# A change to a kernel

A Trainium2 kernel in raw Bass for eight cores. Each change is traced through the code before it is run; then its result is given, and at the end why.

## The inputs

From the reference program:

~~~python
kernel_name = 'mk_vit_tower_d1_tok_img2048_r4_9c4b92'
~~~

The reference program's inputs, by name, type and shape, before any split over the cores:

~~~text
x: float32 [16, 192, 64, 2]
L0_tok_log_dt: float32 [192]
L0_tok_B_ri: float32 [192, 64, 2]
L0_tok_inv_A_real: float32 [192, 64]
L0_tok_A_imag: float32 [192, 64]
L0_attn_qk_w: float32 [512, 512]
L0_attn_vg_w: float32 [1024, 512]
L0_attn_o_w: float32 [512, 512]
L0_attn_a_w: float32 [16, 512]
L0_attn_b_w: float32 [16, 512]
L0_attn_b_bias: float32 [16]
L0_attn_beta_bias: float32 [16]
L0_attn_A_log: float32 [16]
L0_attn_dt_bias: float32 [16]
L0_attn_q_conv_w: float32 [256, 1, 4]
L0_attn_k_conv_w: float32 [256, 1, 4]
L0_attn_v_conv_w: float32 [512, 1, 4]
L0_ffn_gate_up_packed: int32 [2816, 64]
L0_ffn_gate_up_scales: float16 [4, 2816]
L0_ffn_down_packed: int32 [512, 176]
L0_ffn_down_scales: float16 [11, 512]
~~~

## The kernel

This version passes the check below. Parts that the changes do not touch are left out, as marked.

~~~python
import math
from contextlib import ExitStack
import concourse.bass as bass
from concourse import mybir
F32 = mybir.dt.float32
F16 = mybir.dt.float16
F8 = mybir.dt.float8e4
I32 = mybir.dt.int32
ALU = mybir.AluOpType
ACT = mybir.ActivationFunctionType
X = mybir.AxisListType.X
CORES = 8
P = 128
B = 2
T = 192
C = 512
N = 64
H, DK, DV = 16, 16, 32
TC = P // B
NCH = T // TC
SUB = 16
NS = TC // SUB
HH, H8 = 2, 8
U = B * HH
KC = C // P
TAPS = 4
HIST = TAPS - 1
NM = 8
FF = 1408
KF = FF // P
DOWN_FIRST = 6
FG = 2 * FF
NA, NB = 16, 32
HT = T // 2
TP = 16
PC = TC // (2 * TP)
R_POWERS = ((1, 2), (2, 4), (3, 8), (4, 16))
L_POWERS = ((5, 1), (6, 2), (7, 4), (8, 8))
DVE_LEFTS = (1,)
SAMPLES = U * NS
PAIR, COLS = 2 * SUB, 3 * 2 * SUB
# ... lines 42 to 54 left out
UP_PIECES = 4
# ... lines 56 to 75 left out
def program(nc, ins, out):
    ctx = ExitStack()
    def sb(name, shape, dt=F32):
        return ctx.enter_context(nc.sbuf_tensor(name, shape, dt))
    def sem(name):
        return ctx.enter_context(nc.semaphore(name))
    def dram(name, shape):
        return nc.dram_tensor(name, shape, F32, kind="Internal").ap()
    with ctx:
        names = {"ident": P, "pairs": 2, "by_head": SPAN, "by_row": 4 * SPAN, "lower": 2 * SUB * SUB, "taps": NM * TAPS, "pair_bias": 3}
        consts = sb("consts", [P, sum(names.values())])
        ident, pairs, by_head, by_row, lower, taps, pair_bias = (
            consts[:, a - w:a] for a, w in ((sum(list(names.values())[:n + 1]), w) for n, w in enumerate(names.values())))
# ... lines 89 to 91 left out
        shift = sb("shift", [P, 2], I32)
        decay_rate = sb("decay_rate", [P, 1])
        wqkv, wg, wo = sb("wqkv", [P, KC, 2 * C]), sb("wg", [P, KC, C]), sb("wo", [P, KC, C])
        wab = sb("wab", [P, KC, 2 * H])
        wgu, wdn = sb("wgu", [P, KC, FG]), sb("wdn", [P, KF, C])
        work = sb("work", [P, KF * P + 4 * P + KC * P])
        hid = work[:, 0:KF * P].rearrange("p (m r) -> p m r", r=P)
        sg = work[:, KF * P:(KF + 4) * P].rearrange("p (k n) -> p k n", k=2)
# ... lines 100 to 107 stand in the diff
        stat = sb("stat", [P, NCH, 2, 16])
        cb, cv = sb("cb", [P, NM, B, HIST + TC]), sb("cv", [P, NM, P])
        ee, yy = sb("ee", [P, C]), sb("yy", [P, C])
        gate = sb("gate", [P, KC, P])
        arena = sb("arena", [P, SAMPLES * COLS + SAMPLES * 2 * PAIR])
        tpk = arena[:, 0:SAMPLES * COLS].rearrange("p (n x) -> p n x", x=COLS)
        kksb = arena[:, SAMPLES * COLS:].rearrange("p (n x) -> p n x", x=2 * PAIR)
        kq = sb("kq", [P, 2, SAMPLES, 2, PAIR])
        kt = sb("kt", [P, SAMPLES, PAIR])
        vt, vsb = sb("vt", [P, SAMPLES, DV]), sb("vsb", [P, 2, SAMPLES, DV])
        zz = sb("zz", [P, 2, SAMPLES, 2 * PAIR])
        kkp, zp = sb("kkp", [P, SUB, PAIR]), sb("zp", [P, 4, SUB])
        inv, inv_t = sb("inv", [P, 2, SUB]), sb("inv_t", [P, 2, SUB])
        mask_q = sb("mask_q", [P, SUB, SUB])
        gw = sb("gw", [P, 12, SUB])
        gp = sb("gp", [P, 2, 2 * SUB])
        dec = sb("dec", [P, SUB, SUB])
        am, tm = sb("am", [P, 17 * SUB]), sb("tm", [P, 17 * SUB])
        xm, prod = sb("xm", [P, 64]), ee
        zsb = am[0:2 * H, 0:P]
        pz = sb("pz", [P, SUB, PZ])
        pzh = sb("pzh", [P, 2, SAMPLES, PZ])
        state, carry, rr = sb("state", [P, U, DV]), sb("carry", [P, 3, U, DV]), sb("rr", [P, U, DV])
        osb, norms = sb("osb", [P, SAMPLES, DV]), sb("norms", [P, 3, SAMPLES])
# ... lines 132 to 135 left out
        xri = arena[:, 2120:2120 + 4 * HT].rearrange("p (r t b) -> p r t b", r=2, b=B)
        flat = wdn[:].rearrange("p k n -> p (k n)")
        def cut(q):
            k = q % 2
            if q < UP_PIECES:
                width, nib = UPW, flat[:, 3 * UPW + k * UPW:3 * UPW + (k + 1) * UPW]
# ... lines 142 to 148 stand in the diff
        ps = ctx.enter_context(nc.psum_tensor("ps", [P, 8, 512], F32))
        hd = dram("h_scratch", (NCH, TC, NA, B, NB))
        kkd = dram("kk_scratch", (NCH, SAMPLES, H8 // 2, SUB, 2, PAIR))
        pzd = dram("pz_scratch", (NCH, P, SUB, PZ))
        block = ctx.enter_context(nc.Block())
        def sems(prefix, names):
            return [sem(prefix + n) for n in names.split()]
# ... lines 156 to 162 stand in the diff
        l_sq, l_sum, l_in = sems("l_", "sq sum in")
        k_bd, k_gram, k_sb, k_out, k_in, k_t = sems("k_", "bd gram sb out in t")
        v_sb = sem("v_sb")
        p_z, p_e, p_one, p_ln, p_dif, p_dec, p_mask, p_pz, p_out, p_in = sems("p_", "z e one ln dif dec mask pz out in")
        r_sol, r_key, r_z, r_zp, r_ks, r_r, r_zk, r_s, r_o = sems("r_", "sol key z zp ks r zk s o")
        o_sq, o_on, o_g, o_att, o_res = sems("o_", "sq on g att res")
        f_xn, f_xTp, f_xT, f_gu, f_sg, f_hid, f_y, f_sy, f_res, f_out = sems("f_", "xn xTp xT gu sg hid y sy res out")
        dve_done, pool_done = sem("dve_done"), sem("pool_done")
        N_CONST = 2
        def sp_order(made, fetch, load, evacuate, pairwise, invert, samplewise, down):
# ... lines 173 to 176 left out
            made(0)
            fetch(0)
            evacuate(0)
# ... lines 180 to 183 left out
            made(1)
            invert(0)
            samplewise(0)
            fetch(1)
            load(4)
            evacuate(1)
            pairwise(1)
            made(2)
            fetch(2)
            invert(1)
            samplewise(1)
            evacuate(2)
# ... lines 196 to 198 left out
            down(0)
            down(1)
            down(2)
        def dve_order(rights, lefts, codes, normalise, take, decays, growth, spans, masks, flip, invert, start, resid, renew, output, gated, attend, hidden, down):
# ... lines 203 to 207 left out
            normalise(0)
            codes(1)
            rights(2)
            take(0, 0)
            decays(0)
            rights(3)
            growth(0)
            flip(0)
            spans(0)
            masks(0)
            take(0, 1)
            rights(4)
            invert(0)
            codes(6)
            codes(2)
            resid(0, 0)
            start(0)
            normalise(1)
            rights(5)
            renew(0, 0)
            resid(0, 1)
            renew(0, 1)
            resid(0, 2)
            renew(0, 2)
            resid(0, 3)
            renew(0, 3)
            codes(7)
            output(0)
            gated(0)
            decays(1)
            take(1, 0)
            growth(1)
            attend(0)
            codes(3)
            spans(1)
# ... lines 243 to 249 left out
            take(1, 1)
            hidden(0, 4)
            start(1)
            normalise(2)
            resid(1, 0)
# ... lines 255 to 257 left out
            resid(1, 1)
            take(2, 0)
            renew(1, 1)
            resid(1, 2)
# ... lines 262 to 281 left out
            resid(2, 1)
            renew(2, 1)
            hidden(1, 3)
            resid(2, 2)
            renew(2, 2)
            resid(2, 3)
            renew(2, 3)
            output(2)
# ... lines 290 to 292 left out
            attend(2)
            hidden(2, 0)
            hidden(2, 1)
            down(1)
# ... lines 297 to 300 left out
            down(2)
        def pool_order(lefts, codes):
# ... lines 303 to 307 left out
            lefts(3)
            codes(6)
            lefts(4)
            lefts(5)
            codes(2)
# ... lines 313 to 321 stand in the diff
            fetch(0)
            normalise(0)
# ... lines 324 to 330 stand in the diff
            take(0, 1)
            decays(0)
            growth(0)
            half(2)
            sums(0)
# ... lines 336 to 345 stand in the diff
            start(0, 0)
            start(0, 1)
            half(4)
# ... lines 349 to 355 stand in the diff
            take(1, 1)
            act_qk(1)
            growth(1)
            expand(1)
            opened(1)
            attend(0)
            evacuate(1, 0)
            half(5)
            rotate(0)
            evacuate(1, 1)
            sums(1)
            spans(1)
# ... lines 368 to 372 left out
            act_v(1)
            solve(1)
            hidden(0, 5)
            start(1, 0)
            normalise(2)
            start(1, 1)
            turn(2)
            gates(2)
            take(2, 0)
            spread(2)
            act_qk(2)
            take(2, 1)
            expand(2)
            sums(2)
# ... lines 387 to 392 left out
            down(0)
            attend(1)
            rotate(1)
            hidden(1, 0)
            opened(2)
            hidden(1, 1)
            act_v(2)
            solve(2)
# ... lines 401 to 404 left out
            output(2)
            hidden(1, 4)
            hidden(1, 5)
            attend(2)
            rotate(2)
            down(1)
# ... lines 411 to 416 left out
            down(2)
        def pe_order(tok, normalise, project, ab, spread, opened, sums, gram, start, keys, parts, attend, rotate, hidden, down_first, down, warm):
            tok(0)
            tok(1)
            normalise(0)
            project(0, 0)
            ab(0)
            spread(0)
            project(0, 1)
            tok(2)
            keys(0, 0)
            sums(0)
            opened(0)
            gram(0)
            tok(3)
            start(0, 0)
            start(0, 1)
            tok(4)
            normalise(1)
            parts(0, 0)
            keys(0, 1)
            parts(0, 1)
            ab(1)
            keys(0, 2)
            parts(0, 2)
            keys(0, 3)
            parts(0, 3)
            project(1, 0)
            spread(1)
            project(1, 1)
            tok(5)
            attend(0)
            sums(1)
            opened(1)
            gram(1)
            rotate(0)
            hidden(0, 0)
            hidden(0, 1)
            keys(1, 0)
# ... lines 456 to 461 left out
            normalise(2)
# ... lines 463 to 465 left out
            keys(1, 1)
            spread(2)
# ... lines 468 to 488 left out
            keys(2, 1)
            parts(2, 1)
            keys(2, 2)
            parts(2, 2)
            hidden(1, 4)
            keys(2, 3)
# ... lines 495 to 497 left out
            attend(2)
            down(1)
            rotate(2)
# ... lines 501 to 507 left out
            down(2)
        def counted(order, names):
            before, passed = {}, dict.fromkeys(names, 0)
            def noting(name):
                def piece(*at_):
                    before[(name, *at_)] = dict(passed)
                    passed[name] += 1
                return piece
# ... lines 516 to 522 stand in the diff
            scale = cut(q)[1]
            if q < UP_PIECES:
                sides = lambda a: a.rearrange("p (a n) -> p a n", a=2)
                return [(sides(wgu[:, k, :])[:, :, q * UP_HALF:(q + 1) * UP_HALF], sides(value[:, k:4 * UPW:4]), sides(scale)) for k in range(KC)]
            if q == UP_PIECES:
                odd = cut(q)[0].bitcast(F8)
                return [(wdn[:, k, :], (odd if k % 2 else value)[:, k // 2:4 * C:4], scale) for k in range(DOWN_TILES)]
            return [(wdn[:, DOWN_TILES + q - UP_PIECES - 1, :], value[:, 3:4 * C:4], scale)]
        def decoded_before(engine, q):
            passed = DECODE[:DECODE.index(q) + 1]
            engine.wait_ge(dve_decoded, sum(DVE_TILES[p] for p in passed))
            engine.wait_ge(pool_decoded, sum(POOL_TILES[p] for p in passed))
        def sample(g, b, s):
            return (g * B + b) * NS + s
        def by_sample(a):
            return a.rearrange("p (g n h i) -> p g h n i", g=HH, h=2, i=SUB)
        def token_rows(g):
            return hsb[32 * g:32 * g + NA * B, :].rearrange("p (q l) -> p q l", l=NB)
        def token_major(c, b):
            return htok[b * TC:(b + 1) * TC, c, :].rearrange("t (a l) -> t a l", l=NB)
        units = [(g, b) for g in range(HH) for b in range(B)]
        quads = [slice(PAIR * k, PAIR * (k + 1)) for k in range(P // PAIR)]
        def conv_rows(m):
            if m < 4:
                return cv[:, m, :].rearrange("p (b t) -> p b t", b=B), lambda a: a
            there = by_sample(cv[:, 4:8, :].rearrange("p m r -> p (m r)"))[:, (m - 4) // 2, (m - 4) % 2]
            return there.rearrange("p (b s) i -> p b s i", b=B), lambda a: a.rearrange("p b (s i) -> p b s i", i=SUB)
# ... lines 550 to 554 left out
        def _(sp):
# ... lines 556 to 559 left out
            for dst, name in ((wqkv, "wqkv"), (wg, "wg"), (wo, "wo")):
                sp.dma_start(dst[:], ins[name].rearrange("(k p) n -> p k n", p=P)).then_inc(weights_in, 16)
            sp.dma_start(wab[:], ins["wab"].rearrange("(k p) n -> p k n", p=P)).then_inc(weights_in, 16)
            def load_codes(q):
# ... lines 564 to 567 left out
                if q < UP_PIECES:
                    cols = slice(q * UPW, (q + 1) * UPW)
                    for half in range(2):
                        sp.dma_start(words_[half * N:(half + 1) * N], ins["gup"][:, cols]).then_inc(code_in[q], 16)
# ... lines 572 to 574 left out
                elif q == UP_PIECES:
                    sp.wait_ge(a_h, NCH * PC)
                    sp.dma_start(words_[:, 0:C], ins["dnp"][0:P, :]).then_inc(code_in[q], 16)
                    for g in range(8):
                        sp.dma_start(scale[g * 16:g * 16 + 16, 0:C], ins["dns"][g:g + 1, :].to_broadcast([16, C])).then_inc(code_in[q], 16)
                else:
                    y = q - UP_PIECES - 1
                    rest = ins["dnp"][P + 16 * y:P + 16 * y + 16, :]
                    sp.dma_start(words_[:, 0:C], rest.unsqueeze(1).to_broadcast([16, 8, C])).then_inc(code_in[q], 16)
                    sp.dma_start(scale[:, 0:C], ins["dns"][8 + y:9 + y, :].to_broadcast([P, C])).then_inc(code_in[q], 16)
            def made(c):
                sp.wait_ge(a_hsb, 2 * c + 2)
                for g in range(4 if c else 2):
                    sp.dma_start(hd[c, g::4].rearrange("q a b l -> (a b) q l"), token_rows(g)).then_inc(a_hout, 16)
            def fetch(c):
                sp.wait_ge(a_hout, 16 * 4 * (c + 1))
                for b in range(B if c else 1):
                    sp.dma_start(token_major(c, b), hd[c, :, :, b, :]).then_inc(a_hin, 16)
            def evacuate(c):
                sp.wait_ge(k_sb, HH * (c + 1))
                for k, rows_ in enumerate(quads):
                    dst = kkd[c, :, k].rearrange("n j h x -> j n (h x)")
                    sp.dma_start(dst, kksb[rows_.start:rows_.start + SUB]).then_inc(k_out, 16)
# ... lines 598 to 605 left out
            def samplewise(c):
# ... lines 607 to 609 left out
                src = pzd[c].rearrange("(n h) i x -> (h i) n x", h=H8)
                sp.dma_start(pzh[:, c % 2], src).then_inc(p_in, 16)
            def down(c):
                sp.wait_ge(f_res, c + 1)
                for b in range(B):
                    sp.dma_start(out[b, c * TC:(c + 1) * TC, :], htok[b * TC:(b + 1) * TC, c, :]).then_inc(f_out, 16)
            sp_order(made, fetch, load_codes, evacuate, pairwise, invert, samplewise, down)
            sp.wait_ge(a_hout, 16 * 4 * NCH)
# ... lines 618 to 621 left out
        def _(dve):
            count = [0]
            def go(i):
                count[0] += 1
                i.then_inc(dve_done, 1)
            def settle():
                dve.wait_ge(dve_done, count[0])
# ... lines 629 to 638 stand in the diff
            k, r, bits = expw[0], expw[1], expw[2].bitcast(I32)
            def behind(n):
                dve.wait_ge(dve_done, count[0] - n)
                return dve
            halves_ = slice(0, HT), slice(HT, 2 * HT + 1)
# ... lines 644 to 711 left out
            def squares(k):
                lo, im = power_at(k), imaginary_at(k)
                both = powers[:, lo:im + 1:im - lo, :]
                dve.wait_ge(a_pow, k) if k else None
                go(behind(1).tensor_tensor(sq2, both, both, ALU.mult))
                dve.scalar_tensor_tensor(powers[:, imaginary_at(k + 1), :], powers[:, lo, :], 2.0, powers[:, im, :], ALU.mult, ALU.mult).then_inc(a_pow, 1)
# ... lines 718 to 748 left out
            fr4, fi4 = (a.unsqueeze(1).unsqueeze(3).to_broadcast([P, 2, HT, B]) for a in (fr, fi))
            x1, x2 = (arena[:, k * 4 * HT:(k + 1) * 4 * HT].rearrange("p (r t b) -> p r t b", r=2, b=B) for k in (0, 2))
# ... lines 751 to 755 left out
            dve.wait_ge(a_pow, 8)
            settle()
            dve.tensor_tensor(first[:, 0], x1[:, 0], x2[:, 0], ALU.subtract).then_inc(a_first, 1)
            dve.scalar_tensor_tensor(first[:, 1], x1[:, 1], -1.0, x2[:, 1], ALU.mult, ALU.subtract).then_inc(a_first, 1)
            dve.wait_ge(const_in, 16 * N_CONST)
            settle()
            dve.wait_ge(a_first, 2)
            dve.tensor_tensor(pair_bias[:, 1:2], pair_bias[:, 1:2], pair_bias[:, 2:3], ALU.add).then_inc(dve_set, 1)
# ... lines 764 to 770 stand in the diff
                    at_ = power_at(k)
                    full = [P, 2, TP, m]
                    old, new = right[:, :, :, 0:m], right[:, :, :, m:2 * m]
                    cross = ee[:, 0:2 * TP * m].rearrange("p (r t j) -> p r t j", r=2, j=m)
                    go(dve.tensor_tensor(new, old, powers[:, at_, cols].unsqueeze(1).unsqueeze(3).to_broadcast(full), ALU.mult))
                    step(dve.tensor_tensor(cross, right[:, ::-1, :, 0:m], powers[:, at_ + 1:at_ + 3, cols].unsqueeze(3).to_broadcast(full), ALU.mult))
                    last = dve.tensor_tensor(new, new, cross, ALU.add)
# ... lines 778 to 785 stand in the diff
                    full = [P, 2, TP, w]
                    old, new = left[:, :, :, 0:w], left[:, :, :, w:2 * w]
                    cross = ee[:, 0:2 * TP * w].rearrange("p (r t j) -> p r t j", r=2, j=w)
                    go(dve.tensor_tensor(new, old, powers[:, at_, cols].unsqueeze(1).unsqueeze(3).to_broadcast(full), ALU.mult))
                    step(dve.tensor_tensor(cross, left[:, ::-1, :, 0:w], powers[:, at_ + 1:at_ + 3, cols].unsqueeze(3).to_broadcast(full), ALU.mult))
                    last = dve.tensor_tensor(new, new, cross, ALU.add)
                    last.then_inc(a_left, 1) if k == 8 else step(last)
            def codes(q):
                src, _, nib, _ = cut(q)
                dve.wait_ge(code_in[q], 16 * CODE_LOADS[q])
                if q in UNPACK_AFTER:
                    decoded_before(dve, UNPACK_AFTER[q])
                def unpacking(part, spare):
# ... lines 799 to 805 stand in the diff
                    unpacking(src, spare).then_inc(unpacked, 1)
                else:
                    by = shift[:, 0:1] if q < UP_PIECES else shift[:, 1:2]
                    step(dve.tensor_scalar(nib, src, by, HIGH_NIBBLES, ALU.logical_shift_left, ALU.bitwise_and))
                    unpacking(nib, src).then_inc(unpacked, 1)
                dve.wait_ge(unpacked, DECODE.index(q) + 1)
                for tile, value, scale in coded(q)[POOL_TILES[q]:]:
                    dve.tensor_tensor(tile, value, scale, ALU.mult).then_inc(dve_decoded, 1)
            def rsqrt(y, v, t, by_row=False):
                step(dve.tensor_scalar(y.bitcast(I32), v.bitcast(I32), -0.5, RSQRT_BITS, ALU.mult, ALU.add))
# ... lines 816 to 824 left out
            def norm(c, w, src):
                st = stat[:, c, w]
                step(dve.bn_stats(st[:, 0:6], src))
# ... lines 828 to 835 left out
            def normalise(c):
                dve.wait_ge(a_hin, 16 * B * (c + 1))
                norm(c, 0, htok[:, c, :])
            def take(c, half):
                dve.wait_ge(b_tap, NM * c + 4 * half + 4)
                ms = range(4 * half, 4 * half + 4)
                for q in range(1, TAPS):
                    for m in ms:
                        there, like = conv_rows(m)
                        i = dve.scalar_tensor_tensor(there, like(cb[:, m, :, q:q + TC]), taps[:, m, q:q + 1], there, ALU.mult, ALU.add)
                        i.then_inc(b_conv, 1) if half == 0 and (q, m) == (TAPS - 1, ms[-1]) else go(i)
# ... lines 847 to 850 left out
                dve.wait_ge(b_vadd if half else b_conv, c + 1)
                dve.tensor_copy(cb[:, ms[0]:ms[-1] + 1, :, 0:HIST], cb[:, ms[0]:ms[-1] + 1, :, TC:TC + HIST]).then_inc(b_vhist if half else b_hist, 1)
            full = [P, SUB, SUB]
            def decays(c):
# ... lines 855 to 859 left out
            def growth(c):
# ... lines 861 to 866 left out
            def spans(c):
# ... lines 868 to 895 left out
            def invert(c):
# ... lines 897 to 903 left out
                turn = xm[:, 0:8].rearrange("p (g i) -> p g i", i=2)
# ... lines 905 to 933 left out
            def resid(c, s):
                n = NS * c + s
                here, by_unit, grown_k, _, decay = unit_parts(c, s)
                dve.wait_ge(p_in, 16 * (c + 1))
                dve.wait_ge(r_ks, n + 1)
                step(dve.tensor_tensor(carry[:, 0], by_unit(ps[:, 7, 0:P]), grown_k, ALU.mult))
                dve.wait_ge(v_sb, c + 1)
                dve.tensor_tensor(rr[:], carry[:, 0], vsb[:, c % 2, here, :], ALU.subtract).then_inc(r_r, 1)
                dve.wait_ge(r_s, n)
                step(dve.tensor_tensor(carry[:, 1], state[:], decay, ALU.mult))
            def renew(c, s):
# ... lines 945 to 947 left out
                dve.tensor_tensor(state[:], carry[:, 1], by_unit(ps[:, 3, 0:P]), ALU.subtract).then_inc(r_s, 1)
                step(dve.tensor_tensor(carry[:, 2], by_unit(ps[:, 3, P:2 * P]), grown_q, ALU.mult))
                dve.wait_ge(o_on, c)
                dve.tensor_tensor(osb[:, here, :], carry[:, 2], by_unit(ps[:, 3, 2 * P:3 * P]), ALU.subtract).then_inc(r_o, 1)
            def output(c):
                total, root, spare = norms[:, 0], norms[:, 1], norms[:, 2]
# ... lines 954 to 956 left out
                rsqrt(root, total, spare)
                step(dve.tensor_tensor(osb[:], osb[:], root.unsqueeze(2).to_broadcast([P, SAMPLES, DV]), ALU.mult))
                dve.transpose(yy[:], osb[:].rearrange("p n v -> p (n v)")).then_inc(o_on, 1)
            def gated(c):
# ... lines 961 to 965 left out
                for g in range(HH):
                    there, opened = (a[:, 2 * g:2 * g + 2, :].rearrange("p h (n i) -> p h n i", i=SUB) for a in (of, gate))
                    i = dve.tensor_tensor(there, by_sample(yy[:])[:, g], opened, ALU.mult)
                i.then_inc(o_g, 1)
            def attend(c):
                dve.wait_ge(o_att, c + 1)
                dve.tensor_tensor(htok[:, c, :], htok[:, c, :], ps[:, OUT_BANK[c], :], ALU.add).then_inc(o_res, 1)
                dve.wait_ge(o_res, c + 1)
                norm(c, 1, htok[:, c, :])
            def hidden(c, j):
# ... lines 976 to 979 left out
                dve.tensor_tensor(hid[:, m:m + w, :].rearrange("p m r -> p (m r)"), sg[:, n % 2, 0:w * P], ps[:, 4 + n % 2, 2 * P:(2 + w) * P], ALU.mult).then_inc(f_hid, 1)
            def down(c):
                st = stat[:, c, 1]
                dve.wait_ge(f_sy, c + 1)
                step(dve.tensor_scalar(st[:, 12:13], st[:, 12:13], 1.0 / C, EPS_Y / FP8_SCALE ** 4, ALU.mult, ALU.add))
                rsqrt(st[:, 13:14], st[:, 12:13], st[:, 14:15], True)
                dve.scalar_tensor_tensor(htok[:, c, :], ps[:, 6, :], st[:, 13:14], htok[:, c, :], ALU.mult, ALU.add).then_inc(f_res, 1)
# ... lines 987 to 993 stand in the diff
                i.then_inc(pool_done, 1)
            def settle():
                pool.wait_ge(pool_done, count[0])
            def step(i):
                go(i)
                settle()
            def lefts(i):
                cols = slice(i * TP, (i + 1) * TP)
# ... lines 1002 to 1008 stand in the diff
                    full = [P, 2, TP, w]
                    old, new = left[:, :, :, 0:w], left[:, :, :, w:2 * w]
                    real = powers[:, at_, cols].unsqueeze(1).unsqueeze(3).to_broadcast(full)
                    sides = powers[:, at_ + 1:at_ + 3, cols].unsqueeze(3).to_broadcast(full)
                    go(pool.tensor_tensor(new, old, real, ALU.mult))
                    if m < NA // 2:
                        cross = left_t[:].rearrange("p t a -> p (t a)")[:, 0:2 * TP * w].rearrange("p (r t j) -> p r t j", r=2, j=w)
                        step(pool.tensor_tensor(cross, left[:, ::-1, :, 0:w], sides, ALU.mult))
# ... lines 1017 to 1021 left out
                    pool.tensor_tensor(new[:, 1], new[:, 1], left_t[:], ALU.add).then_inc(a_left, 1)
            def codes(q):
                pool.wait_ge(unpacked, DECODE.index(q) + 1)
                if q == UP_PIECES:
# ... lines 1026 to 1030 left out
        def _(act):
            act.dma_start(cc[:, 0:3, :], ins["coef"]).then_inc(set_in, 16)
            act.wait_ge(sin_in, 1)
            act.activation(cc[:, 6:8, :], cc[:, 6:8, :], ACT.Sin).then_inc(sin_out, 1)
            act.wait_ge(a_pow, 4)
            act.activation(powers[:, 3:13:3, :], powers[:, 4:14:3, :], ACT.Copy, scale=-1.0).then_inc(a_neg, 1)
# ... lines 1037 to 1055 stand in the diff
                    act.dma_start(hd[c, g::4].rearrange("q a b l -> (a b) q l"), token_rows(g)).then_inc(a_hout, 16)
            def fetch(c):
                act.wait_ge(a_hout, 16 * 4 * (c + 1))
                act.dma_start(token_major(c, 1), hd[c, :, :, 1, :]).then_inc(a_hin, 16)
            def rows_used(*piece):
                n = before_act[piece]
                act.wait_ge(b_xTp, n["normalise"])
                act.wait_ge(l_sum, n["act_qk"])
                act.wait_ge(f_xTp, n["attend"])
                act.wait_ge(f_sy, n["down"])
            def normalise(c):
                st = stat[:, c, 0]
                act.wait_ge(n_scale, before_dve["normalise", c]["normalise"] + before_dve["normalise", c]["attend"] + 1)
                rows_used("normalise", c)
                act.activation(xn[:], htok[:, c, :], ACT.Identity, scale=st[:, 9:10], bias=st[:, 11:12]).then_inc(b_xn, 1)
            def turn(c):
# ... lines 1072 to 1075 left out
                act.activation(xT[:].rearrange("p k r -> p (k r)"), ps[:, 4, :], ACT.Copy).then_inc(b_xT, 1)
            def taken(c, half):
                ms = slice(4 * half, 4 * half + 4)
                act.wait_ge(b_qkv, 2 * c + half + 1)
                act.activation(cb[:, ms, :, HIST:], ps[:, 5 - half, :].rearrange("p (m b t) -> p m b t", m=4, b=B), ACT.Copy).then_inc(b_cb, 1)
                act.wait_ge(b_cb, 2 * c + half + 1)
                for m in range(4 * half, 4 * half + 4):
                    there, like = conv_rows(m)
                    act.activation(there, like(cb[:, m, :, 0:TC]), ACT.Copy, scale=taps[:, m, 0:1]).then_inc(b_tap, 1)
            def take(c, half):
                if half == 0:
# ... lines 1087 to 1094 left out
            def act_qk(c):
# ... lines 1096 to 1100 left out
            def expand(c):
# ... lines 1102 to 1104 left out
                for which in (1, 0):
                    src = cv[:, 2 * which:2 * which + 2, :].rearrange("p g (n i) -> p g n i", i=SUB)
                    for h in range(2):
                        dst = kq[:, c % 2, :, which, h * SUB:(h + 1) * SUB].rearrange("p (g n) i -> p g n i", g=HH)
                        act.activation(dst, src, ACT.Copy, scale=pairs[:, h:h + 1]).then_inc(k_bd, 1)
            def solve(c):
                act.wait_ge(p_in, 16 * (c + 1))
                act.wait_ge(r_z, HH * c)
                for h in range(2):
                    dst = tpk[:, :, 0:2 * PAIR].rearrange("p n (z x) -> p n z x", z=2)[:, :, :, h * SUB:(h + 1) * SUB]
                    src = pzh[:, c % 2, :, 0:2 * SUB].rearrange("p n (z x) -> p n z x", z=2)
                    act.activation(dst, src, ACT.Copy, scale=pairs[:, h:h + 1]).then_inc(r_sol, 1)
            def sums(c):
                act.wait_ge(l_sum, c + 1)
                act.wait_ge(p_mask, c)
                act.activation(zp[:, 2:4, :], ps[:, 5, 0:2 * SUB].rearrange("p (z i) -> p z i", z=2)[:, ::-1], ACT.Copy).then_inc(l_in, 1)
            def gates(c):
                act.wait_ge(b_ab, c + 1)
                act.wait_ge(p_pz, c)
                act.activation(zsb, ps[0:2 * H, 6, 0:P], ACT.Copy).then_inc(b_zsb, 1)
            def spread(c):
                act.wait_ge(b_zp, c + 1)
                act.wait_ge(p_z, c)
                act.activation(zp[:, 0:2, :], ps[:, 6, P:P + 2 * SUB].rearrange("p (z i) -> p z i", z=2), ACT.Copy).then_inc(b_zin, 1)
            def act_v(c):
                act.wait_ge(b_vadd, c + 1)
                if c >= 2:
                    act.wait_ge(r_r, NS * (c - 1))
                act.activation(vsb[:, c % 2], vt[:], ACT.Silu).then_inc(v_sb, 1)
            def opened(c):
                act.wait_ge(b_gp, c + 1)
                act.wait_ge(o_g, c)
                act.activation(gate[:].rearrange("p m r -> p (m r)"), ps[:, 6, :], ACT.Silu).then_inc(b_gate, 1)
            def decays(c):
                act.wait_ge(p_z, c + 1)
                act.activation(gw[:, 4:6, :], gw[:, 2:4, :], ACT.Exp).then_inc(p_e, 1)
            def growth(c):
                act.wait_ge(p_one, c + 1)
                act.activation(gw[:, 7, :], gw[:, 4, :], ACT.Ln).then_inc(p_ln, 1)
            def spans(c):
# ... lines 1145 to 1147 left out
                act.activation(gw[:, 9, :], gp[:, 0, SUB:], ACT.Exp).then_inc(p_dec, 1)
            def evacuate(c, g):
                act.wait_ge(k_out, 64 * c)
                act.wait_ge(k_gram, HH * c + g + 1)
                dst = kksb[:, g * B * NS:(g + 1) * B * NS, :].rearrange("p n (h q i) -> p n q h i", h=2, q=2)
                src = ps[:, 1 + g, :].rearrange("p (n q h i) -> p n q h i", q=2, h=2, i=SUB)
                for q in range(2):
                    i = act.activation(dst[:, :, q], src[:, :, q], ACT.Copy)
                i.then_inc(k_sb, 1)
            def start(c, g):
# ... lines 1158 to 1160 left out
                act.activation(zz[:, c % 2, g * B * NS:(g + 1) * B * NS, :].rearrange("p n x -> p (n x)"), ps[:, 1 + g, :], ACT.Copy).then_inc(r_zp, 1)
            def output(c):
# ... lines 1163 to 1165 left out
            def attend(c):
                st = stat[:, c, 1]
                act.wait_ge(n_scale, before_dve["attend", c]["normalise"] + before_dve["attend", c]["attend"] + 1)
                rows_used("attend", c)
                src = htok[:, c, :].rearrange("p (w k s) -> p k s w", k=KC, s=2)
                act.activation(xn[:].rearrange("p (k s w) -> p k s w", k=KC, s=2), src, ACT.Identity, scale=st[:, 9:10], bias=st[:, 11:12]).then_inc(f_xn, 1)
            def rotate(c):
                act.wait_ge(f_xTp, c + 1)
                act.wait_ge(f_gu, len(PAIRS) * c)
                act.activation(x2T[:].rearrange("p k r -> p (k r)"), ps[:, OUT_BANK[c], :], ACT.Copy).then_inc(f_xT, 1)
            def hidden(c, j):
# ... lines 1177 to 1179 left out
                if n >= 2:
                    act.wait_ge(f_hid, n - 1)
                act.activation(sg[:, n % 2, 0:w * P], ps[:, 4 + n % 2, 0:w * P], ACT.Silu, scale=FP8_SCALE).then_inc(f_sg, 1)
            def down(c):
                st = stat[:, c, 1]
# ... lines 1185 to 1191 stand in the diff
            pe.wait_ge(dve_set, 1)
            def emptied_4(*piece):
                n = before_pe[piece]
                pe.wait_ge(b_xT, n["normalise"])
                pe.wait_ge(b_cb, n["project"] // 2 * 2)
                if n["hidden"]:
                    pe.wait_ge(f_hid, (n["hidden"] + 1) // 2 * 2 - 1)
            def emptied_5(*piece):
                n = before_pe[piece]
                pe.wait_ge(l_in, n["sums"])
# ... lines 1202 to 1204 left out
            def emptied_6(*piece):
                n = before_pe[piece]
                pe.wait_ge(b_zsb, n["ab"])
                pe.wait_ge(b_zin, n["spread"])
                pe.wait_ge(b_gate, n["opened"])
                pe.wait_ge(o_res, min(n["attend"], IN_BANK_6))
                pe.wait_ge(f_xT, min(n["rotate"], IN_BANK_6))
                pe.wait_ge(f_res, n["down"])
            def emptied_for_attend(*piece):
# ... lines 1214 to 1216 left out
                else:
                    n = before_pe[piece]
                    pe.wait_ge(a_hsb, 2 * NCH)
                    pe.wait_ge(o_res, n["attend"])
                    pe.wait_ge(f_xT, n["rotate"])
            def transposed(dst, src, done):
                for k in range(KC):
                    i = pe.transpose(dst[:, k * P:(k + 1) * P], src[:, k * P:(k + 1) * P], ident)
                i.then_inc(done, 1)
            def product(dst, left, right, n=KC):
                for k in range(n):
# ... lines 1228 to 1242 stand in the diff
                emptied_4("normalise", c)
                transposed(ps[:, 4, :], xn[:], b_xTp)
            def project(c, half):
                pe.wait_ge(b_xT, c + 1)
                (emptied_4 if half else emptied_5)("project", c, half)
                if half == 0 and c == 0:
                    pe.wait_ge(weights_in, 16 * 4)
                for m in range(4 * half, 4 * half + 4):
                    i = product(ps[:, 5 - half, (m % 4) * P:(m % 4 + 1) * P], lambda k: wqkv[:, k, m * P:(m + 1) * P], lambda k: xT[:, k, :])
                i.then_inc(b_qkv, 1)
            def ab(c):
# ... lines 1254 to 1256 left out
                product(ps[0:2 * H, 6, 0:P], lambda k: wab[:, k, :], lambda k: xT[:, k, :]).then_inc(b_ab, 1)
            def spread(c):
                pe.wait_ge(b_zsb, c + 1)
                emptied_6("spread", c)
                for z in range(2):
                    for s in range(NS):
                        for u, (g, b) in enumerate(units):
                            i = pe.matmul(ps[32 * u:32 * u + 32, 6, P + z * SUB:P + (z + 1) * SUB], by_row[0:2 * H, 2 * z + g, EARLY - H8 * s:SPAN - H8 * s],
                                          zsb[:, b * TC + s * SUB:b * TC + (s + 1) * SUB], start=(s == 0), stop=(s == NS - 1))
                i.then_inc(b_zp, 1)
            def opened(c):
                emptied_6("opened", c)
                pe.wait_ge(weights_in, 16 * 4)
                pe.wait_ge(b_xT, c + 1)
                for m in range(KC):
                    i = product(ps[:, 6, m * P:(m + 1) * P], lambda k: wg[:, k, m * P:(m + 1) * P], lambda k: xT[:, k, :])
                i.then_inc(b_gp, 1)
            def sums(c):
                pe.wait_ge(l_sq, c + 1)
                emptied_5("sums", c)
                for s in range(NS):
                    for u, (g, b) in enumerate(units):
                        at_ = g * P + b * TC + s * SUB
                        src = sq[:].rearrange("p (z x) -> p z x", z=2)[:, :, at_:at_ + SUB]
                        i = pe.matmul(ps[32 * u:32 * u + 32, 5, 0:2 * SUB], by_head[:, EARLY - H8 * s:SPAN - H8 * s], src, start=(s == 0), stop=(s == NS - 1))
                i.then_inc(l_sum, 1)
            def gram(c):
# ... lines 1284 to 1286 left out
                for g in range(HH):
                    for b in range(B):
                        for s in range(NS):
                            for rows_ in quads:
                                n, at_ = sample(g, b, s), (b * NS + s) * 2 * PAIR
                                i = pe.matmul(ps[rows_.start:rows_.start + SUB, 1 + g, at_:at_ + 2 * PAIR], cv[rows_, 2 + g, b * TC + s * SUB:b * TC + (s + 1) * SUB],
                                              kq[rows_, c % 2, n].rearrange("p q x -> p (q x)"), start=True, stop=True)
                    i.then_inc(k_gram, 1)
            def start(c, g):
# ... lines 1296 to 1298 left out
                for at_ in range(B * NS):
                    n = g * B * NS + at_
                    for rows_ in quads:
                        i = pe.matmul(ps[rows_, 1 + g, at_ * 2 * PAIR:(at_ + 1) * 2 * PAIR], tpk[rows_, n, 0:PAIR], tpk[rows_, n, PAIR:], start=True, stop=True)
                i.then_inc(r_z, 1)
            def tiles(s):
                return [(u, u * NS + s, rows_) for u in range(U) for rows_ in quads]
            def keys(c, s):
                n = NS * c + s
                pe.wait_ge(k_bd, 4 * (c + 1))
                pe.wait_ge(r_s, n)
                for u, at_, rows_ in tiles(s):
                    i = pe.matmul(ps[rows_, 7, u * DV:(u + 1) * DV], kq[rows_, c % 2, at_, 1], state[rows_, u], start=True, stop=True)
                i.then_inc(r_ks, 1)
                pe.wait_ge(r_o, n)
                for u, at_, rows_ in tiles(s):
                    pe.matmul(ps[rows_, 3, P + u * DV:P + (u + 1) * DV], kq[rows_, c % 2, at_, 0], state[rows_, u], start=True, stop=True)
            def parts(c, s):
                n = NS * c + s
                pe.wait_ge(r_r, n + 1)
                pe.wait_ge(r_zp, HH * (c + 1))
                for first in (PAIR, 0):
                    for u, at_, rows_ in tiles(s):
                        to = (0 if first else 2 * P) + u * DV
                        i = pe.matmul(ps[rows_, 3, to:to + DV], zz[rows_, c % 2, at_, first:first + PAIR], rr[rows_, u], start=True, stop=True)
                i.then_inc(r_zk, 1)
            def warm(i):
                pe.wait_ge(r_r, before_pe["warm", i]["keys"])
                for _ in range(WARM):
                    pe.matmul(ps[:, 7, P:2 * P], ident, ident, start=True, stop=True)
            def attend(c):
                pe.wait_ge(o_g, c + 1)
                emptied_for_attend("attend", c)
                product(ps[:, OUT_BANK[c], :], lambda k: of[:, k, :], lambda k: wo[:, k, :]).then_inc(o_att, 1)
            def rotate(c):
                pe.wait_ge(f_xn, c + 1)
                emptied_for_attend("rotate", c)
                transposed(ps[:, OUT_BANK[c], :], xn[:], f_xTp)
# ... lines 1337 to 1356 left out
            def down(c):
# ... lines 1358 to 1409 left out
~~~

## The check

Each version is built for the chip and then run in the instruction-level simulator with its race detector on. The run must end, and the outputs must be finite and agree with the reference within bounds. A version can fail by a data race, a semaphore race, a deadlock, NaN or inf, wrong values, a read of memory that it has not written, or a refusal by the build. The simulator fills memory that was never written with NaN and refuses most reads of bytes that still belong to an earlier tile.

## Change 1, to the kernel above

~~~diff
--- before.py
+++ after.py
@@ -100,8 +100,7 @@
         x2T = work[:, (KF + 4) * P:].rearrange("p (k r) -> p k r", r=P)
         powers = sb("powers", [P, 26, HT])
         first = sb("first", [P, 2, HT, B])
-        right, left = sb("right", [P, 2, TP, NB]), sb("left", [P, 2, TP, NA * B])
-        padded = sb("padded", [P, 2, TP, 2, NB])
+        rights_, lefts_ = sb("right", [P, 2, 2, TP, NB]), sb("left", [P, 2, 2, TP, NA * B])
         left_t = sb("left_t", [P, TP, NA])
         htok, xn, xT = sb("htok", [P, NCH, C]), sb("xn", [P, C]), sb("xT", [P, KC, P])
         hsb, sq = sb("hsb", [P, C]), xn
@@ -142,7 +141,7 @@
                 code_, scale_ = flat[:, k * UPW:(k + 1) * UPW], flat[:, 2 * UPW + k * UPW // 2:2 * UPW + (k + 1) * UPW // 2]
             else:
                 width = C
-                own = padded[:].rearrange("p r t h l -> p (r t h l)") if q == UP_PIECES else work
+                own = rights_[:].rearrange("p k r t l -> p (k r t l)") if q == UP_PIECES else work
                 code_, scale_ = own[:, k * C:(k + 1) * C], own[:, 2 * C + k * C // 2:2 * C + (k + 1) * C // 2]
                 nib = own[:, 3 * C:4 * C]
             return code_.bitcast(I32), scale_.bitcast(F16), nib.bitcast(I32), width
@@ -156,7 +155,7 @@
         const_in, weights_in, exp_in, set_in, x_in, dve_set, sin_in, sin_out = sems("", "const_in weights_in exp_in set_in x_in dve_set sin_in sin_out")
         code_in = [sem("code_in%d" % q) for q in range(len(TILES))]
         unpacked, dve_decoded, pool_decoded = (sem(n) for n in ("unpacked", "dve_decoded", "pool_decoded"))
-        a_pow, a_neg, a_first, a_zero, a_right, a_left, a_pad, a_h, a_hsb, a_hout, a_hin = sems("a_", "pow neg first zero right left pad h hsb hout hin")
+        a_pow, a_neg, a_first, a_right, a_left, a_h, a_hsb, a_hout, a_hin = sems("a_", "pow neg first right left h hsb hout hin")
         n_scale = sem("n_scale")
         b_xn, b_xTp, b_xT, b_qkv, b_cb, b_tap, b_conv, b_silu, b_hist, b_vadd, b_vhist = sems("b_", "xn xTp xT qkv cb tap conv silu hist vadd vhist")
         b_ab, b_zsb, b_zp, b_zin, b_gp, b_gate = sems("b_", "ab zsb zp zin gp gate")
@@ -313,9 +312,7 @@
             codes(7)
             codes(3)
             codes(4)
-        def act_order(pad, half, made, fetch, normalise, turn, take, act_qk, expand, solve, sums, gates, spread, act_v, opened, decays, growth, spans, evacuate, start, output, attend, rotate, hidden, down):
-            pad(0)
-            pad(1)
+        def act_order(half, made, fetch, normalise, turn, take, act_qk, expand, solve, sums, gates, spread, act_v, opened, decays, growth, spans, evacuate, start, output, attend, rotate, hidden, down):
             half(0)
             half(1)
             made(0)
@@ -324,7 +321,6 @@
             turn(0)
             take(0, 0)
             gates(0)
-            pad(2)
             spread(0)
             act_qk(0)
             expand(0)
@@ -336,10 +332,8 @@
             evacuate(0, 0)
             spans(0)
             evacuate(0, 1)
-            pad(3)
             act_v(0)
             half(3)
-            pad(4)
             opened(0)
             solve(0)
             normalise(1)
@@ -349,7 +343,6 @@
             turn(1)
             gates(1)
             output(0)
-            pad(5)
             spread(1)
             take(1, 0)
             decays(1)
@@ -516,7 +509,7 @@
             order(*(noting(name) for name in names))
             return before
         before_dve = counted(dve_order, ("rights", "lefts", "codes", "normalise", "take", "decays", "growth", "spans", "masks", "flip", "invert", "start", "resid", "renew", "output", "gated", "attend", "hidden", "down"))
-        before_act = counted(act_order, ("pad", "half", "made", "fetch", "normalise", "turn", "take", "act_qk", "expand", "solve", "sums", "gates", "spread", "act_v", "opened", "decays", "growth", "spans", "evacuate", "start", "output", "attend", "rotate", "hidden", "down"))
+        before_act = counted(act_order, ("half", "made", "fetch", "normalise", "turn", "take", "act_qk", "expand", "solve", "sums", "gates", "spread", "act_v", "opened", "decays", "growth", "spans", "evacuate", "start", "output", "attend", "rotate", "hidden", "down"))
         before_pe = counted(pe_order, ("tok", "normalise", "project", "ab", "spread", "opened", "sums", "gram", "start", "keys", "parts", "attend", "rotate", "hidden", "down_first", "down", "warm"))
         def coded(q):
             value = cut(q)[2].bitcast(F8)
@@ -629,10 +622,10 @@
             def step(i):
                 go(i)
                 settle()
-            for a in (cb[:, :, :, 0:HIST], state[:], gp[:], tm[:], ps[:, 1:3, :], right[:, 1, :, 0]):
+            for a in (cb[:, :, :, 0:HIST], state[:], gp[:], tm[:], ps[:, 1:3, :], rights_[:, :, 1, :, 0]):
                 go(dve.memset(a, 0.0))
             settle()
-            go(dve.memset(right[:, 0, :, 0], 1.0))
+            go(dve.memset(rights_[:, :, 0, :, 0], 1.0))
             step(dve.memset(tm[:, 0:256:17], 1.0))
             dve.wait_ge(exp_in, 16)
             ai, br, bi, ar, t1, t2, s_, c_, em, er, ei, t3, fr, fi = (cc[:, i, :] for i in range(14))
@@ -764,7 +757,9 @@
             dve.wait_ge(dve_set, 1)
             def rights(i):
                 cols = slice(i * TP, (i + 1) * TP)
-                dve.wait_ge(a_pad, 2 * i)
+                right = rights_[:, i % 2]
+                if i >= 2:
+                    dve.wait_ge(a_h, i - 1)
                 dve.wait_ge(a_neg, 1)
                 step(dve.tensor_copy(right[:, :, :, 1], powers[:, 0:2, cols]))
                 for k, m in R_POWERS:
@@ -778,8 +773,10 @@
                     last.then_inc(a_right, 1) if k == 4 else step(last)
             def lefts(i):
                 cols = slice(i * TP, (i + 1) * TP)
+                left = lefts_[:, i % 2]
                 dve.wait_ge(a_neg, 2)
-                dve.wait_ge(a_h, i)
+                if i >= 2:
+                    dve.wait_ge(a_h, i - 1)
                 step(dve.tensor_copy(left[:, :, :, 0:B], first[:, :, cols, :]))
                 for k, m in L_POWERS:
                     at_, w = power_at(k), m * B
@@ -799,7 +796,7 @@
                     step(dve.tensor_scalar(spare, part, MAGNITUDES, 2, ALU.bitwise_and, ALU.logical_shift_right))
                     return dve.scalar_tensor_tensor(part, part, SIGNS, spare, ALU.bitwise_and, ALU.bitwise_or)
                 if q == UP_PIECES:
-                    spare = padded[:].rearrange("p r t h l -> p (r t h l)")[:, C:2 * C].bitcast(I32)
+                    spare = rights_[:].rearrange("p k r t l -> p (k r t l)")[:, C:2 * C].bitcast(I32)
                     step(dve.tensor_scalar(nib, src, 4, HIGH_NIBBLES, ALU.logical_shift_left, ALU.bitwise_and))
                     step(dve.tensor_scalar(src, src, HIGH_NIBBLES, None, ALU.bitwise_and))
                     step(unpacking(nib, spare))
@@ -987,7 +984,6 @@
             dve_order(rights, lefts, codes, normalise, take, decays, growth, spans, masks, flip, invert, start, resid, renew, output, gated, attend, hidden, down)
         @block.gpsimd
         def _(pool):
-            pool.memset(padded[:], 0.0).then_inc(a_zero, 1)
             count = [0]
             def go(i):
                 count[0] += 1
@@ -1002,7 +998,9 @@
                 pool.wait_ge(a_first, 2)
                 pool.wait_ge(a_neg, 2)
                 pool.wait_ge(a_pow, 8)
-                pool.wait_ge(a_h, i)
+                left = lefts_[:, i % 2]
+                if i >= 2:
+                    pool.wait_ge(a_h, i - 1)
                 step(pool.tensor_copy(left[:, :, :, 0:B], first[:, :, cols, :]))
                 for k, m in L_POWERS:
                     at_, w = power_at(k), m * B
@@ -1037,19 +1035,11 @@
             act.wait_ge(a_pow, 8)
             act.activation(powers[:, 16:26:3, :], powers[:, 15:25:3, :], ACT.Copy, scale=-1.0).then_inc(a_neg, 1)
             act.wait_ge(const_in, 16 * N_CONST)
-            act.wait_ge(a_zero, 1)
-            def pad(i):
-                act.wait_ge(a_right, i + 1)
-                act.wait_ge(a_h, i)
-                for h in range(2):
-                    part = slice(h * N, (h + 1) * N)
-                    act.activation(padded[part, :, :, h, :], right[part], ACT.Copy).then_inc(a_pad, 1)
             def half(i):
                 act.wait_ge(a_h, i + 1)
                 act.wait_ge(a_hout, 16 * 4 * (i // PC))
-                part = slice(i % PC * 128, (i % PC + 1) * 128)
-                src, dst = (a.rearrange("p (h x) -> p h x", h=2)[:, :, part] for a in (ps[:, 0, :], hsb[:]))
-                act.activation(dst, src, ACT.Copy).then_inc(a_hsb, 1)
+                part = slice(i % PC * P, (i % PC + 1) * P)
+                act.activation(hsb[:].rearrange("p (h x) -> p h x", h=2)[:, :, part], ps[:, 0:8:7, 2 * P:][:, :, part], ACT.Copy).then_inc(a_hsb, 1)
             def made(c):
                 act.wait_ge(a_hsb, 2 * c + 2)
                 for g in range(2, 4):
@@ -1185,7 +1175,7 @@
                 act.wait_ge(f_y, c + 1)
                 rows_used("down", c)
                 act.activation(xn[:], ps[:, 6, :], ACT.Square, accum_out=st[:, 12:13]).then_inc(f_sy, 1)
-            act_order(pad, half, made, fetch, normalise, turn, take, act_qk, expand, solve, sums, gates, spread, act_v, opened, decays, growth, spans, evacuate, start, output, attend, rotate, hidden, down)
+            act_order(half, made, fetch, normalise, turn, take, act_qk, expand, solve, sums, gates, spread, act_v, opened, decays, growth, spans, evacuate, start, output, attend, rotate, hidden, down)
         @block.tensor
         def _(pe):
             pe.wait_ge(const_in, 16 * N_CONST)
@@ -1228,15 +1218,17 @@
                     i = pe.matmul(dst, left(k), right(k), start=(k == 0), stop=(k == n - 1))
                 return i
             def tok(i):
-                pe.wait_ge(a_zero, 1)
-                pe.wait_ge(a_hsb, i)
-                pe.wait_ge(a_pad, 2 * i + 2)
+                pe.wait_ge(a_right, i + 1)
+                if i >= 2:
+                    pe.wait_ge(a_hsb, i - 1)
                 pe.wait_ge(a_left, i + 1)
                 for t in range(TP):
                     g, q = t % 4, i % PC * (TP // 4) + t // 4
-                    dst = ps[32 * g:32 * g + 32, 0, :].rearrange("p (h x) -> p h x", h=2)[:, :, q * NB:(q + 1) * NB]
-                    pe.matmul(dst, left[:, 0, t, :], padded[:, 0, t, :, :], start=True, stop=False)
-                    x = pe.matmul(dst, left[:, 1, t, :], padded[:, 1, t, :, :], start=False, stop=True)
+                    for r in range(2):
+                        for h in range(2):
+                            part = slice(h * N, (h + 1) * N)
+                            dst = ps[32 * g:32 * g + 32, 7 * h, 2 * P + q * NB:2 * P + (q + 1) * NB]
+                            x = pe.matmul(dst, lefts_[part, i % 2, r, t, :], rights_[part, i % 2, r, t, :], start=(r == 0), stop=(r == 1))
                 x.then_inc(a_h, 1)
             def normalise(c):
                 pe.wait_ge(b_xn, c + 1)
~~~

### Trace

1. Hunks in order.
 - `right`, `left`, `padded` become `rights_` [P,2,2,TP,NB] and `lefts_` [P,2,2,TP,NA*B].
 - The piece-4 code buffer in `cut` moves from `padded` to `rights_`.
 - Semaphores `a_zero` and `a_pad` go.
 - All `pad` calls leave `act_order` and its name list.
 - The DVE memsets act on `rights_`.
 - `rights(i)` takes slot i%2 and waits `a_h >= i-1` for i>=2.
 - DVE `lefts(i)` takes slot i%2 and its wait changes from `a_h >= i` to the same late form.
 - `spare` moves to `rights_`.
 - The Pool memset of `padded` goes; Pool `lefts` gets the same new wait.
 - ACT `pad` goes; `half` reads banks 0 and 7, columns 256 to 511.
 - `tok(i)` waits `a_right >= i+1`, `a_hsb >= i-1` (i>=2) and `a_left >= i+1`, and issues four K=64 matmuls per t into banks 0 and 7.

2. Sizes. `padded` had 2*16*2*32 = 2048 floats per partition, and `rights_` has 2*2*16*32 = 2048. Old total: right 1024, left 1024, padded 2048 = 4096. New total: 2048+2048 = 4096. There is no growth. Piece 4 needs 4C = 2048 floats, which fits exactly; `spare` at C:2C has the same place as before. Its loader waits `a_h >= NCH*PC` = 6, so every `tok` has finished reading `rights_`.

3. Is the arithmetic the same? The old product used a block-diagonal moving operand: rows 0..63 held data for h=0, rows 64..127 for h=1, zero elsewhere. The new one contracts `part` = 0:64 into bank 0 and 64:128 into bank 7. The stationary operand `lefts_[part, i%2, r, t, :]` is 64x32, the moving one 64x32, the output 32x32. Both operands start at partition 0 or 64, the output at 32g. The products agree.

4. Accumulation flags. For each t the order is r0h0 start, r0h1 start, r1h0 stop, r1h1 stop. The Trainium skill's PSUM page says a start clears bits over one bank and the written quadrants. The two open groups lie in different banks, so the second start leaves the first group alone. The different row tiles also go to different banks. This closes.

5. Columns. TP=16, PC=2. For i=0, q = 0..3, columns 256..383. For i=1, q = 4..7, columns 384..511. For i=5, i%2=1, 384..511 again. `ps[:, 0:8:7, 2*P:]` is [128,2,256], and `part` takes 0..127 or 128..255 of it; the `hsb` view has the same shape. g covers 0..3, so all 128 partitions are written before `half` reads.

6. Slot seeding. `rights_[:, :, 1, :, 0]` gets 0 and `rights_[:, :, 0, :, 0]` gets 1 in both slots. `rights` writes columns 1 to 31 and never column 0, so slot reuse keeps the seed. `rights(2)` waits `a_h >= 1`, and tok(0) was the last reader of slot 0; `rights(5)` waits 4, which covers tok(3). Closed.

7. Who increments `a_left`? DVE `lefts` ends with `last.then_inc(a_left, 1) if k == 8`; Pool `lefts` ends with `.then_inc(a_left, 1)`. `DVE_LEFTS = (1,)` gives index 1 to DVE, and the printed Pool calls include 3, 4, 5; index 0 is by that constant Pool's. Before the change `dve.wait_ge(a_h, i)` made lefts(1) wait for tok(0), and tok(0) had waited for `a_left >= 1`. That forced Pool's increment first.

8. Now lefts(1) has i=1, so no `a_h` wait. It keeps `dve.wait_ge(a_neg, 2)`, an ACT event. Pool's lefts(0) waits `a_first`, `a_neg`, `a_pow`, and again nothing from DVE's lefts(1). Does anything else put lefts(0) before lefts(1)? rights(0) and rights(1) touch only DVE work and `a_neg`. The first lines of both orders are left out; a decode wait there could in principle link Pool to DVE, but no printed line does.

9. Value by value: `tok(0)` does `pe.wait_ge(a_left, 1)`. Pool lefts(0) takes the semaphore 0 to 1 in one schedule; DVE lefts(1) takes it 0 to 1 in another. In the second, tok(0) reads `lefts_` slot 0 while Pool still writes it. One count can be reached by either of two unordered increments, on different engines.

10. From tok(2) on, the wait of 3 needs all of 0, 1, 2 or a later one; lefts(3) waits `a_h >= 2`, hence tok(1), so the trouble sits on the first trips.

11. Bank use between `tok` and `half`. tok(1) has no `a_hsb` wait, while half(0) waits only `a_h >= 1`. PE may write bank 0 columns 384.. as ACT reads bank 0 columns 256... The PSUM page makes a collision depend on bank and quadrant, not address. The old `pe.wait_ge(a_hsb, i)` excluded it. This is a second fault, of the bank-conflict kind.

12. Bank 7 has other users. `keys(0,0)` follows tok(2) on PE and waits `k_bd >= 4`, which ACT expand(0) gives; the printed calls place `half(2)` afterwards on ACT with no signal back to keys. So keys can write bank 7 columns 0..127 while half(2) reads bank 7. DVE `resid` also reads `ps[:, 7, 0:P]`, unordered with half(3). `warm` waits on `r_r` before it writes other columns of bank 7, which shows bank-level care there and none in the new `half`.

13. Weighing. Arithmetic, sizes, slots and seeding hold. Two kinds of ordering fault remain. The `a_left` ambiguity comes earliest, at the wait of tok(0), and exists whichever engine is quicker; the bank overlaps come after tok(0) and depend on bank-level judgement. On timing Pool's lefts(0) probably ends first, since DVE has `rights` work as well, so the values may be right while the semaphore is still ambiguous. The forecast is a semaphore race on `a_left`, with a PSUM bank conflict as the next candidate.

Verdict before the run: it fails with a semaphore race (chance of passing: 7 in 100).

### Result

The version failed with a semaphore race.

~~~text
SemaphoreRace: DVE (I-507) increments semaphore 123:a_left from 1 to 2 and is not ordered after PE (I-2227)'s wait for it >= 1, which can be met by Pool (I-1690) (incremented it to 1) and also by this update: on hardware the wait may pass after either.
~~~

## Trying a fix

Steps 8 to 10 found it: Pool's I-1690 (1) and DVE's I-507 (2) on semaphore 123:a_left, with PE's I-2227 waiting for 1. Each increment must follow its predecessor's. Steps 11 and 12 found bank overlaps; moving tok(4) behind parts(0, 0) also keeps it off resid(0, 0)'s bank 7.

~~~diff
--- before.py
+++ after.py
@@ -425,7 +425,7 @@
             start(0, 0)
             start(0, 1)
-            tok(4)
             normalise(1)
             parts(0, 0)
+            tok(4)
             keys(0, 1)
             parts(0, 1)
@@ -786,4 +786,6 @@
                     go(dve.tensor_tensor(new, old, powers[:, at_, cols].unsqueeze(1).unsqueeze(3).to_broadcast(full), ALU.mult))
                     step(dve.tensor_tensor(cross, left[:, ::-1, :, 0:w], powers[:, at_ + 1:at_ + 3, cols].unsqueeze(3).to_broadcast(full), ALU.mult))
+                    if k == 8:
+                        dve.wait_ge(a_left, i)
                     last = dve.tensor_tensor(new, new, cross, ALU.add)
                     last.then_inc(a_left, 1) if k == 8 else step(last)
@@ -1018,4 +1020,5 @@
                     step(pool.tensor_tensor(new[:, 0], new[:, 0], left_t[:], ALU.add))
                     step(pool.tensor_tensor(left_t[:], old[:, 0], sides[:, 1], ALU.mult))
+                    pool.wait_ge(a_left, i)
                     pool.tensor_tensor(new[:, 1], new[:, 1], left_t[:], ALU.add).then_inc(a_left, 1)
             def codes(q):
@@ -1220,6 +1223,5 @@
             def tok(i):
                 pe.wait_ge(a_right, i + 1)
-                if i >= 2:
-                    pe.wait_ge(a_hsb, i - 1)
+                pe.wait_ge(a_hsb, i)
                 pe.wait_ge(a_left, i + 1)
                 for t in range(TP):
@@ -1300,4 +1302,5 @@
                 pe.wait_ge(k_bd, 4 * (c + 1))
                 pe.wait_ge(r_s, n)
+                pe.wait_ge(a_hsb, before_pe["keys", c, s]["tok"])
                 for u, at_, rows_ in tiles(s):
                     i = pe.matmul(ps[rows_, 7, u * DV:(u + 1) * DV], kq[rows_, c % 2, at_, 1], state[rows_, u], start=True, stop=True)
~~~

With both last additions waiting for `a_left >= i`, the increments come in the order of i, so no wait of `tok` can be met by another. The two slots and the K=64 products stay. The new waits on `a_hsb` keep banks 0 and 7 to one engine. The main risk is a deadlock through left-out waits of ACT before half(2) or half(4); the printed order shows no cycle, so a pass is likely. Chance of passing: 77 in 100.

The patched version passed the check.

The run confirms that the two waits on `a_left` close the race, and that the new waits and order do not deadlock; the patched version was not run on a chip. It cures the fault. No run tested the bank hunks alone. "The new waits on `a_hsb` keep banks 0 and 7 to one engine" is false: `tok(3)` precedes `resid(0, 0)` through SP's `made(1)` and `samplewise(0)`, `tok(4)` follows it by its move. "Each increment must follow its predecessor's" is too strict: an increment that a wait does not count may instead be ordered after that wait. Given up: overlap of `tok(i)` with `half(i - 1)`.

## Why change 1 failed

In the passing kernel `dve.wait_ge(a_h, i)` held `lefts(1)` until `tok(0)` had passed its wait, so DVE's count came after that wait. Where all increments of a semaphore are 1, as here, one that a `wait_ge` does not count must be ordered after the wait, or after the increments that the wait counted; in change 1 DVE's is ordered after neither.

A chip can be harmed: if DVE counts first, `tok(0)` reads slot 0 of `lefts_` while Pool is still writing it. How often that would happen is not run.

The trace in hindsight. The forecast was right. Steps 7 to 9 decided it, and they hold.

Step 7 inferred from `DVE_LEFTS` that index 0 is Pool's, as the call itself is not printed, and step 8 left open an ordering in left-out lines. The message settles both.

The second fault, in steps 11 and 12, is not reported and was not run separately. Step 12 goes too far where it calls `resid` unordered with `half(3)`: SP's `made(1)` waits for `a_hsb` to be 4, and SP issues the load that `resid(0, 0)` awaits on `p_in` after that. In the patched version `pe.wait_ge(a_hsb, i)` is back for every i, `keys` waits for the `half` calls of the `tok` calls before it, and `tok(4)` follows `parts(0, 0)`.

To carry over. When double buffering relaxes a wait on one of two engines that increment the same semaphore, check whether that wait was also what ordered an increment after a consumer's wait that does not count it, or after the increments which that wait counts.
